# A change to a kernel

A Trainium2 kernel in raw Bass. Each change is traced through the code before it is run; then its result is given, and at the end why.

## The inputs

From the reference program:

~~~python
kernel_name = 'mk_vit_tower_d1_tok_img768_r4_a4e7ed'
~~~

The reference program's inputs, by name, type and shape:

~~~text
x: float32 [16, 3, 64, 64]
L0_tok_W0: float32 [64, 48]
L0_tok_b0: float32 [64]
L0_tok_W1: float32 [64, 192]
L0_tok_b1: float32 [64]
L0_tok_W2: float32 [64, 768]
L0_tok_b2: float32 [64]
L0_tok_Wf: float32 [192, 192]
L0_tok_bf: float32 [192]
L0_tok_idx0: int32 [4096]
L0_tok_idx1: int32 [1024]
L0_tok_idx2: int32 [256]
L0_attn_w_qkv: float32 [192, 576]
L0_attn_w_out: float32 [192, 192]
L0_attn_b_out: float32 [192]
L0_attn_ln_g: float32 [192]
L0_attn_ln_b: float32 [192]
L0_ffn_Wr: float32 [16, 192]
L0_ffn_W1: float32 [16, 192, 768]
L0_ffn_b1: float32 [16, 768]
L0_ffn_W2: float32 [16, 768, 192]
L0_ffn_b2: float32 [16, 192]
~~~

## The kernel

This version passes the check below. Parts that the changes do not touch are left out, as marked.

~~~python
import concourse.bass as bass
from concourse import mybir
from contextlib import ExitStack
def vit_tower(nc, x0, x1, x2, w0t, w1t, w2t, b012, wft, bf, idx0, idx1, idx2, w_qkv, w_out, b_out, ln_g, ln_b,
              wrt, ew1, eb1, ew2, eb2, c_ident, c_tri, c_interp1, c_interp2, c_iota, out):
    fp32, bf16, i32, u32 = mybir.dt.float32, mybir.dt.bfloat16, mybir.dt.int32, mybir.dt.uint32
    ALU, ACT, AX = mybir.AluOpType, mybir.ActivationFunctionType, mybir.AxisListType
    ds = bass.ds
    P = 128
    B, T, E = out.shape
    TT = T // P
    NT = B * TT
    GP = 16
    C0, C1, C2 = (a.shape[1] // B for a in (x0, x1, x2))
    T1, T2 = idx1.shape[0] // GP, idx2.shape[0] // GP
    EM = w0t.shape[1]
    KH = E // 2
    HD, HEADS = 16, E // 16
    U, HU = 4, HEADS // 4
# ... lines 20 to 26 left out
    X0, X1, X2 = GP * C0, GP * C1, GP * C2
    QC = 2 * E // P
    STAGE = (slice(0, 2), slice(2, QC))
    RUNS = {0: ((0, 0, P), (1, 0, E - P), (1, E - P, P)), 1: ((2, 0, P),)}
    NX1, NX2 = X1 // KH, X2 // P
    G1, B2 = GP // NX1, P // T2
    assert X0 + T2 + T1 == P
# ... lines 34 to 54 left out
    o2_d = nc.dram_tensor("level2_rows", (B * T2, E), fp32).ap()
    qk_d = nc.dram_tensor("qk_parts", (2, 2, NPART, E, T), bf16).ap()
# ... lines 57 to 63 left out
    with ctx:
        def sb(name, shape, dt=fp32):
            return ctx.enter_context(nc.sbuf_tensor(name, shape, dt))
        def ps(name, shape):
            return ctx.enter_context(nc.psum_tensor(name, shape, fp32))
        def sem(name):
            return ctx.enter_context(nc.semaphore(name))
        ident = sb("ident", [P, P])
        ident16 = sb("ident16", [P, P], bf16)
        tri = sb("tri", [P, P])
        tri16 = sb("tri16", [P, P], bf16)
        ones16 = sb("ones16", [P, P], bf16)
        ones = sb("ones", [P, P])
        mhalf = sb("mhalf", [P, TT])
        epsc = sb("epsc", [P, TT])
        warm = sb("warm", [P, 1])
        w0s = sb("w0s", [X0, EM])
        w1s = sb("w1s", [KH, NX1, EM])
        w2s = sb("w2s", [P, NX2, EM])
        wf = sb("wf", [EM, 3, E])
        bcol = sb("bcol", [EM, 3])
        brep = sb("brep", [EM, 3, P])
# ... lines 86 to 94 stand in the diff
        lng_b = sb("lng_b", [P, E])
        lnb_b = sb("lnb_b", [P, E])
        i0 = sb("i0", [P, TT, GP], i32)
        i1 = sb("i1", [P, T1 * GP // P], i32)
        i2 = sb("i2", [P, T2 * GP // P], i32)
        n_shared, n_pixels = 17800, 5840
        shared = sb("shared", [P, n_shared])
        pixels = sb("pixels", [P, n_pixels])
        def carve(memory, size):
            at = [0]
            def part(shape, dt=fp32):
                n = 1
                for d in shape[1:]:
                    n *= d
                if dt == bf16:
                    n //= 2
                a = memory[0:shape[0], at[0]:at[0] + n]
                at[0] += n
# ... lines 113 to 122 left out
        g2 = early_pixels([P, T2 * GP // P, B * C2])
        g1r = early_pixels([P, T1 * GP // P, B * C1])
        g0 = early_pixels([P, TT, GP, B * C0])
        g1 = carve(pixels, n_pixels)([T1, GP, B * C1])
        hrow = carve(pixels, n_pixels)([P, B, E])
# ... lines 128 to 135 left out
        qk = early([P, NPART, QC, T], bf16)
        qkr = early([P, QC, T])
        qs, ks = [early([KM, HEADS, T], bf16)], [early([KM, HEADS, T], bf16)]
        x2r = early([P, B // B2, X2])
# ... lines 140 to 143 left out
        qs.append(early([KM, HEADS, T], bf16))
        ks.append(early([KM, HEADS, T], bf16))
        pT = early([P, HEADS, 2 * T])
        N_QK1 = NPART * QC * T // 2 + QC * T + HEADS * T
        N_X2 = B // B2 * (2 * X2 + E) + 2 * TOPK * TT + 2 * PR
        v = [sb(f"v{p}", [P, TT, HEADS, 2 * HD]) for p in range(2)]
        negmax = sb("negmax", [P, TT, HEADS])
        nmr = sb("nmr", [P, 2, TT, HH])
        nm = sb("nm", [P, 2, TT, NPART, HH], bf16)
        nmT = sb("nmT", [NPART * HH, 2, T], bf16)
        x1T_ = [sb("x1T", [KH, 2, T])]
        LIVE = 2 * T + TT * (2 * NE + 16 + TOPK) + TT * NE // 2 + TOPK * TT * (2 * NE + 1)
        over_x2 = carve(shared, N_QK1 + N_X2)
        over_x2([P, N_QK1 + N_X2 - LIVE])
        x1T_.append(over_x2([KH, 2, T]))
        lm = over_x2([P, TT, NE + 8])
        ls = over_x2([P, TT, NE + TOPK])
        ix = over_x2([P, TT, 8], u32)
        hot = over_x2([P, TOPK, TT, NE])
        cnt = over_x2([P, TT, NE], bf16)
        prod = over_x2([P, TOPK, TT, NE])
# ... lines 165 to 173 stand in the diff
        on = sb("on", [P, TT, HEADS, HD])
        onT = sb("onT", [KH + 1, 2 * T])
        yb = sb("yb", [P, TT, E])
        st2 = sb("st2", [P, TT, 6])
        mv2 = sb("mv2", [P, TT, 2])
        rs2 = sb("rs2", [P, TT])
        var2 = sb("var2", [P, TT])
        yn = sb("yn", [P, TT, E])
        yg = sb("yg", [P, TT, E])
        yl = sb("yl", [P, TT, E])
        st3 = sb("st3", [P, TT, 6])
        mv3 = sb("mv3", [P, TT, 2])
        rs3 = sb("rs3", [P, TT])
        var3 = sb("var3", [P, TT])
        xr = [sb(f"xr{p}", [P, TT, TOPK, RW]) for p in range(2)]
        padt = sb("padt", [P, PR, RW])
        x2T = sb("x2T", [KH, 2 * T])
        ex = sb("ex", [P, NT, NE + TOPK])
# ... lines 192 to 257 left out
        BK = ps("BK", [P, 8, 512])
        S, ST, M0, M1 = BK[:, 0:HU, :], BK[:, HU:2 * HU, :], BK[:, 6, :], BK[:, 7, :]
        def own_bank(n, which):
            return which == 1 and isinstance(n, int) and n == 0
        H = [[BK[:, b + c // HC, c % HC * P:(c % HC + 1) * P] for c in range(FC)] for b in (0, 6, 4)]
        LO, HI = slice(0, RT), slice(RT, P)
        XT = BK[:, 2:4, 0:P].rearrange("p h (s t) -> p h s t", s=2)
        Y = [BK[:, 4 + h, 0:E] for h in range(2)]
        def hidden(t):
            if t < NEARLY:
                return H[2 if t == 1 else 0]
            return H[(t - NEARLY + 1) % 2]
        names = ("ld_const ld_fold ld_idx0 ld_idx1 ld_idx2 ga0 ga1 ga2 dve_init pool_init act_xs "
                 "pe_xT pe_h pe_x1T pe_q pe_k pe_v pe_s pe_nmT pe_st pe_pv "
                 "pe_oT pe_onT pe_yat pe_x2T pe_lg act_xT act_x1T act_q act_k act_nmT act_exp "
                 "act_oT act_onT act_x2T dve_max pool_nmp pool_nm dve_on dve_rden act_h dve_st1 dve_mv1 dve_x1 dve_q dve_k pool_q3 pool_k3 act_q2 act_k2 act_v "
                 "act_yb dve_st2 dve_mv2 dve_yn dve_st3 dve_mv3 dve_x2 dve_lg dve_pick dve_ls dve_cnt dve_pr dve_adr act_ex pe_rk act_xc dve_ln pool_vid st_id0 st_id1 pool_rs1 pool_rs2 pool_rs3 "
                 "pe_wT act_wT pe_wf act_wf dve_wf dve_g1 dve_b pe_x2T_ act_x2T_ pe_o2 dve_o2 st_o2 ld_x2 ld_o2 pe_x1T_ act_x1T_ pe_o1 act_o1 st_g2 st_g1 ld_g1 st_qA0 st_qA1 st_qB0 st_qB1 ld_qk0 ld_qk1 ld_mx0 ld_mx1 pool_var1 pool_var2 pool_var3 pool_ln pool_h2 pool_r "
                 "r_dve r_diagd pe_row pe_tot r_tab r_early "
                 "m_x0 m_x1 m_x2 m_x3 m_wa0 m_wa1 m_wa2 m_wb0 m_wb1 m_wb2 m_f0 m_f1 m_f2 m_f3 m_tr m_xT m_s1 m_gelu m_s2 m_y "
                 "m_sc0 m_sc1 m_sc2 m_sc3 ld_p0 ld_p1 ld_p2 ld_p3 ld_p4 ld_p5 ld_p6 ld_p7 c_first c_out "
# ... lines 279 to 285 stand in the diff
            def present(i):
                return lambda d: 0 <= i + d < B
            def everywhere(d):
                return True
            for i in range(-high, first):
                step(i, i % 2, present(i))
            with eng.Fori(1, B // 2 - 2) as k:
                step(2 * k + first - 2, first % 2, everywhere)
                step(2 * k + first - 1, 1 - first % 2, everywhere)
            for i in range(first + B - 6, LAST if drain else B - low):
                step(i, i % 2, present(i))
            if drain:
                drain()
        def apart(eng):
            eng.wait_ge(s["ld_const"], n_const)
        def half(i, p):
            return (i - p) // 2
        def wait_prev(eng, which, count):
            if not (isinstance(count, int) and count <= 0):
                eng.wait_ge(which, count)
# ... lines 306 to 385 left out
        def early_total(pe):
            nc.tensor.matmul(M0[:, TT * (E + NE):TT * (E + NE) + NE], ones16[:, :], cum[:, SEEN % 2, 0, :], start=True, stop=True) \
# ... lines 388 to 458 left out
        def late_across(act, t):
# ... lines 460 to 463 left out
            nc.scalar.activation(xtT[p][:, 0:2, :].rearrange("p s (h t) -> p s h t", h=2),
                                 XT[:, :, :, :].rearrange("p h s t -> p s h t"), ACT.Copy)
            nc.scalar.activation(xtT[p][LO, 2, :].rearrange("p (h t) -> p h t", h=2), XT[HI, :, 1, :], ACT.Copy)
            nc.scalar.activation(xtT[p][HI, 2, :].rearrange("p (h t) -> p h t", h=2), XT[LO, :, 0, :], ACT.Copy) \
                .then_inc(s["m_xT"], 1)
        def late_copied(act, t):
# ... lines 470 to 472 left out
            nc.scalar.activation(ysum[r][:, :], Y[0], ACT.Copy).then_inc(s["m_y"], 1)
# ... lines 474 to 517 left out
        def early_counts(dve):
            dve.wait_ge(s["pe_tot"], 1)
            nc.vector.tensor_scalar(seen_i[:, PAD:], M0[:, TT * (E + NE):TT * (E + NE) + NE], float(-P), None, ALU.add) \
                .then_inc(s["r_early"], 1)
        every = run_f[1][:, PAD:].unsqueeze(1).to_broadcast([P, NEARLY, NE])
# ... lines 523 to 527 left out
        def early_entries(dve):
            V = nc.vector
            V.tensor_scalar(seen_g[:, :], seen_i[:, PAD:], float(-P), float(SEG), ALU.mult, ALU.add)
            then(dve, V.tensor_tensor(seen_le[:, :, :], every, early_place[:, :].unsqueeze(2).to_broadcast([P, NEARLY, NE]),
                                      ALU.is_le))
            V.tensor_tensor(seen_st[:, :, :], seen_le[:, :, :], seen_g[:, :].unsqueeze(1).to_broadcast([P, NEARLY, NE]),
# ... lines 534 to 651 left out
                if t + 5 < NTILE:
                    t_fetch(pool, t + 5)
                t_place(pool, t)
        @block.sync
        def _(sp):
            sp.dma_start(i2[:, :], idx2.rearrange("(p c) -> p c", p=P)).then_inc(s["ld_idx2"], 16)
            sp.dma_start(i1[:, :], idx1.rearrange("(p c) -> p c", p=P)).then_inc(s["ld_idx1"], 16)
            sp.dma_start(i0[:, :, :], idx0.rearrange("(c p g) -> p c g", c=TT, g=GP)).then_inc(s["ld_idx0"], 16)
            fold_inputs = [
                (ident[:, :], c_ident),
                (w2s[:, :, :], w2t.rearrange("(c p) e -> p c e", p=P)),
                (w1s[:, :, :], w1t.rearrange("(c p) e -> p c e", p=KH)),
                (w0s[:, :], w0t),
                (wf[:, :, :], wft.rearrange("(l e) n -> e l n", l=3)),
                *((bcol[:, l:l + 1], b012[l * EM:(l + 1) * EM, :]) for l in range(3)),
                (b1r[:, :], eb1),
            ]
            for dst, src in fold_inputs:
# ... lines 670 to 676 stand in the diff
                (tri[:, :], c_tri), (iota[:, :], c_iota),
                (wo[0:KH, :, :], w_out.rearrange("(c p) n -> p c n", p=KH)),
                (wo[KH:KH + 1, 1, :], b_out.rearrange("(a n) -> a n", a=1)),
                (wr[:, :, :], wrt.rearrange("(c p) n -> p c n", p=KH)),
                (lng_b[:, :], ln_g.partition_broadcast(P)),
                (lnb_b[:, :], ln_b.partition_broadcast(P)),
            ]
            for dst, src in before_rows:
                sp.dma_start(dst, src).then_inc(s["ld_const"], 16)
            def a_mx(m, p, v):
                sp.wait_ge(s["act_nmT"], 2 * m + v + 1)
                sp.dma_start(qs[p][KS:KM, v * HH:(v + 1) * HH, :], nmT[:, v, :]).then_inc(s[f"ld_mx{v}"], 16)
            def st_qk(n, p, which):
                apart(sp)
                sp.wait_ge(s["pool_k3" if which else "pool_q3"], n + 1)
                for c, lo, hi in RUNS[which]:
                    at, w = (c * P + lo) % E, (c * P + lo) // E
                    sp.dma_start(qk_d[p, w][:, at:at + hi - lo, :].rearrange("b r t -> r b t"), qk[lo:hi, :, c, :]) \
# ... lines 695 to 722 left out
                if on(0):
                    a_mx(i, p, 1)
            by_image = g2_d.rearrange("b (p c) n -> c p b n", p=P)
            rows = g2_d.rearrange("(k b) (t g) n -> k (b t) (g n)", b=B2, g=GP)
            sp.wait_ge(s["ga2"], 16 * (T2 * GP // P))
            for c in range(T2 * GP // P):
                sp.dma_start(by_image[c], g2[:, c, :].rearrange("p (b n) -> p b n", n=C2)).then_inc(s["st_g2"], 16)
            for dst, src in behind_rows:
                sp.dma_start(dst, src).then_inc(s["ld_const"], 16)
            sp.wait_ge(s["st_g2"], 16 * (T2 * GP // P))
            for k in range(B // B2):
                sp.dma_start(x2r[:, k, :], rows[k]).then_inc(s["ld_x2"], 16)
            sp.wait_ge(s["ga1"], 16 * (T1 * GP // P))
            sp.dma_start(g1_d.rearrange("(p c) n -> p c n", p=P), g1r[:, :, :]).then_inc(s["st_g1"], 16)
            sp.wait_ge(s["st_g1"], 16)
            sp.dma_start(g1[:, :, :], g1_d.rearrange("(t g) n -> t g n", g=GP)).then_inc(s["ld_g1"], 16)
            sp.wait_ge(s["dve_o2"], 1)
# ... lines 740 to 746 stand in the diff
        def _(pe):
            pe.wait_ge(s["ld_fold"], n_fold)
            def transpose(dst, src, n):
                return nc.tensor.matmul(dst, src, ident[0:n, 0:n], start=True, stop=True, is_transpose=True)
            def fold():
                flat = BK[:, 0:2, :].rearrange("p b n -> p (b n)")
                for c in range(NX2):
                    transpose(flat[0:EM, c * P:(c + 1) * P], w2s[:, c, :], P)
                for c in range(NX1):
                    transpose(flat[0:EM, X2 + c * KH:X2 + (c + 1) * KH], w1s[:, c, :], KH)
                transpose(flat[0:EM, X2 + X1:X2 + X1 + X0], w0s[:, :], X0).then_inc(s["pe_wT"], 1)
                pe.wait_ge(s["act_wT"], 1)
                for c in range(NX2):
                    nc.tensor.matmul(BK[:, 2 + c // 2, c % 2 * E:(c % 2 + 1) * E], wT[:, c * P:(c + 1) * P], wf[:, 2, :],
                                     start=True, stop=True)
# ... lines 762 to 768 stand in the diff
                for c in range(FC):
                    last = transpose(BK[:, 7, c * NE:(c + 1) * NE], b1r[:, c * P:(c + 1) * P], NE)
                last.then_inc(s["pe_wf"], 1)
            def level2():
                pe.wait_ge(s["ld_x2"], 16 * (B // B2))
                pe.wait_ge(s["act_wf"], 1)
                for k in range(B // B2):
                    for c in range(NX2):
                        at = k * NX2 + c
                        last = transpose(BK[:, at // 4, at % 4 * P:(at % 4 + 1) * P], x2r[:, k, c * P:(c + 1) * P], P)
# ... lines 779 to 789 stand in the diff
                    for c in range(NX2):
                        last = nc.tensor.matmul(BK[:, 7, k * E:(k + 1) * E], x2Ts[:, k, c, :], w2f[:, c, :],
                                                start=(c == 0), stop=(c == NX2 - 1))
                last.then_inc(s["pe_o2"], 1)
# ... lines 794 to 808 stand in the diff
            def f_xT(n):
# ... lines 810 to 819 stand in the diff
                pe.wait_ge(s["dve_x1"], n + 1)
                for c in range(2):
                    for t in range(TT):
                        last = transpose(M0[0:KH, (c * TT + t) * P:(c * TT + t + 1) * P],
                                         xn1[:, t, c * KH:(c + 1) * KH], P)
                last.then_inc(s["pe_x1T"], 1)
            def f_qk(n, p, which, free, done):
                pe.wait_ge(s["act_x1T"] if own_bank(n, which) else free, n + 1)
                dst = M1 if own_bank(n, which) else M0
                for c in range(QC)[STAGE[which]]:
                    for k in range(2):
                        last = nc.tensor.matmul(dst[:, c % 2 * T:(c % 2 + 1) * T], wqkv[:, k, c * P:(c + 1) * P],
                                                x1T_[p][:, k, :], start=(k == 0), stop=(k == 1))
                last.then_inc(done, 1)
            def f_v(n, p):
                pe.wait_ge(s["act_x1T"], n + 1)
                for t in range(TT):
                    for c in range(2):
                        last = nc.tensor.matmul(M0[:, t * E:(t + 1) * E], x1T_[p][:, c, t * P:(t + 1) * P],
                                                wqkv[:, c, 2 * E:3 * E], start=(c == 0), stop=(c == 1))
                last.then_inc(s["pe_v"], 1)
            def a_s(i, p, u):
# ... lines 842 to 844 left out
                for t in range(TT):
                    for a in range(HU):
                        h = HU * u + a
                        last = nc.tensor.matmul(S[:, a, t * T:(t + 1) * T], qs[p][0:KS, h, t * P:(t + 1) * P],
# ... lines 849 to 857 left out
            def a_st(i, p, u, dst=ST, free=0):
# ... lines 859 to 861 left out
                for t in range(TT):
                    for a in range(HU):
                        h = HU * u + a
                        last = nc.tensor.matmul(dst[:, a, t * T:(t + 1) * T], ks[p][:, h, t * P:(t + 1) * P],
                                                qs[p][:, h, :], start=True, stop=True)
                last.then_inc(s["pe_st"], 1)
            def a_pv(i, p, g, dst=M1):
# ... lines 869 to 871 left out
                for t in range(TT):
                    for a in range(GU):
                        last = nc.tensor.matmul(dst[32 * a:32 * a + 32, 0:T], v[p][:, t, GU * g + a, :],
                                                pT[:, GU * g + a, t * T:(t + 1) * T],
# ... lines 876 to 885 left out
            def b_onT(j, dst=M1):
                pe.wait_ge(s["dve_on"], TT * j + TT)
                for c in range(2):
                    for t in range(TT):
                        f = on[:, t, :, :].rearrange("p h d -> p (h d)")
                        last = transpose(dst[0:KH, (c * TT + t) * P:(c * TT + t + 1) * P],
                                         f[:, c * KH:(c + 1) * KH], P)
                last.then_inc(s["pe_onT"], 1)
            def b_y(j):
                pe.wait_ge(s["act_onT"], j + 1)
                for t in range(TT):
                    for c in range(2):
                        last = nc.tensor.matmul(M1[:, t * E:(t + 1) * E],
                                                onT[0:KH + c, (c * TT + t) * P:(c * TT + t + 1) * P], wo[0:KH + c, c, :],
                                                start=(c == 0), stop=(c == 1))
                last.then_inc(s["pe_yat"], 1)
            def b_x2T(j, dst=M1):
                pe.wait_ge(s["dve_x2"], j + 1)
                for c in range(2):
                    for t in range(TT):
                        last = transpose(dst[0:KH, (c * TT + t) * P:(c * TT + t + 1) * P],
                                         x2c[:, t, c * KH:(c + 1) * KH], P)
                last.then_inc(s["pe_x2T"], 1)
            def b_lg(j, dst=M0):
# ... lines 910 to 916 left out
            def b_rank(j, p):
                pe.wait_ge(s["dve_cnt"], j + 1)
                f = slice(TT * E, TT * E + TT * NE)
                nc.tensor.matmul(M0[:, f], tri16[:, :], cnt[:, :, :].rearrange("p t e -> p (t e)"), start=True, stop=False)
                nc.tensor.matmul(M0[:, f], ones16[:, :], cum[:, p, :, :].rearrange("p t e -> p (t e)"),
                                 start=False, stop=True).then_inc(s["pe_rk"], 1)
            def step(i, p, on):
# ... lines 924 to 963 left out
                if on(3):
                    pe.wait_ge(s["act_xs"], i + 4)
                if on(-1):
                    b_y(i - 1)
                if on(3):
                    apart(pe)
                    if on(-3):
                        pe.wait_ge(s["dve_pr"], i - 2)
                    elif on(2):
                        wait_prev(pe, s["dve_q" if own_bank(i + 2, 1) else "dve_k"], i + 3)
                    f_xT(i + 3)
                if on(0):
                    a_st(i, p, 2)
                    if on(-1):
                        pe.wait_ge(s["act_yb"], i)
                    else:
                        pe.wait_ge(s["act_nmT"], 2 * i + 2)
# ... lines 981 to 987 stand in the diff
                if on(-2):
                    if on(0):
                        pe.wait_ge(s["act_oT"], G * i + 1)
                    elif on(-1):
                        pe.wait_ge(s["act_yb"], i)
                    else:
                        pe.wait_ge(s["act_x2T"], i - 2)
                    b_x2T(i - 2)
                if on(1):
                    if on(3):
                        pe.wait_ge(s["act_h"], i + 4)
                    else:
                        pe.wait_ge(s["dve_pr"], i - 2)
                    if isinstance(i, int) and i == SEEN + 2:
                        pe.wait_ge(s["r_early"], 1)
                    f_v(i + 1, q)
                    if on(-2):
# ... lines 1005 to 1031 left out
            def drain():
# ... lines 1033 to 1048 left out
                a_pv(j, p, 0, M0)
# ... lines 1050 to 1053 left out
                a_pv(j, p, 1, BK[:, HU + 1, :])
                a_pv(j, p, 2, BK[:, HU + 2, :])
# ... lines 1056 to 1063 left out
                b_oT(j, 1, M0)
# ... lines 1065 to 1096 left out
                t_down(pe, 6)
                for t in (8, 9):
                    t_up(pe, t)
                    t_rows(pe, t + 1)
                    t_down(pe, t - 1)
                t_up(pe, 10)
                t_rows(pe, 11)
                table_rows(pe)
                t_down(pe, 9)
                t_up(pe, 11)
                t_rows(pe, 12)
                t_down(pe, 10)
                for t in range(12, NEARLY):
                    t_up(pe, t)
                    t_rows(pe, t + 1)
                    t_down(pe, t - 1)
            fold()
            level2()
# ... lines 1115 to 1121 stand in the diff
        def _(act):
            def copies():
                act.wait_ge(s["pe_wT"], 1)
                nc.scalar.activation(wT[:, :], BK[0:EM, 0:2, :].rearrange("p b n -> p (b n)")[:, 0:X2 + X1 + X0],
                                     ACT.Copy).then_inc(s["act_wT"], 1)
                act.wait_ge(s["pe_wf"], 1)
                nc.scalar.activation(w2f[:, :, :].rearrange("p (b c) e -> p b c e", c=2),
                                     BK[:, 2:5, 0:2 * E].rearrange("p b (c e) -> p b c e", e=E), ACT.Copy)
                nc.scalar.activation(w1f[:, :, :], BK[0:KH, 5, 0:2 * E].rearrange("p (c e) -> p c e", e=E), ACT.Copy) \
                    .then_inc(s["act_wf"], 1)
                nc.scalar.activation(b1T[:, :, :], BK[:, 7, 0:FC * NE].rearrange("p (c e) -> p e c", e=NE), ACT.Copy) \
                    .then_inc(s["act_wf"], 1)
                act.wait_ge(s["pe_x2T_"], 1)
                nc.scalar.activation(x2Ts[:, :, :, :].rearrange("p k c t -> p (k c t)"),
                                     BK[:, 0:3, :].rearrange("p b n -> p (b n)"), ACT.Copy).then_inc(s["act_x2T_"], 1)
                act.wait_ge(s["act_wf"], 2)
                nc.scalar.dma_start(bias_d[:, :, 0:FC].rearrange("e p c -> p e c"), b1T[:, :, :]).then_inc(s["st_bias"], 16)
                nc.scalar.dma_start(bias_d[:, :, FC:FC + E], eb2.unsqueeze(1).to_broadcast([NE, P, E])) \
                    .then_inc(s["st_bias"], 16)
# ... lines 1141 to 1155 stand in the diff
                nc.scalar.activation(x1T_[p][:, :, :].rearrange("p c t -> p (c t)"), M0[0:KH, :], ACT.Copy) \
                    .then_inc(s["act_x1T"], 1)
            def f_qk(n, p, which, ready, done):
                act.wait_ge(ready, n + 1)
                wait_prev(act, s[f"st_q{'B' if which else 'A'}{1 - p}"], (16 if which else 48) * half(n + 1, 1 - p))
                part = qk[:, 0, STAGE[which], :]
                src = M1 if own_bank(n, which) else M0
                nc.scalar.activation(part, src[:, 0:part.shape[1] * T].rearrange("p (c t) -> p c t", t=T), ACT.Copy) \
                    .then_inc(done, 1)
            def f_qk2(n, which, ready, done):
                act.wait_ge(ready, n + 1)
                c = STAGE[which]
                nc.scalar.activation(qk[:, 1, c, :], qkr[:, c, :], ACT.Copy).then_inc(done, 1)
            def f_v(n, p):
                act.wait_ge(s["pe_v"], n + 1)
                wait_prev(act, s["pe_pv"], G * (n - 1))
                nc.scalar.activation(v[p][:, :, :, 0:HD],
                                     M0[:, 0:TT * E].rearrange("p (t h d) -> p t h d", t=TT, d=HD), ACT.Copy) \
                    .then_inc(s["act_v"], 1)
            def a_nmT(i, v):
                act.wait_ge(s["pe_nmT"], 2 * i + v + 1)
                wait_prev(act, s[f"ld_mx{v}"], 16 * i)
                nc.scalar.activation(nmT[:, v, :], M1[0:NPART * HH, 0:T], ACT.Copy).then_inc(s["act_nmT"], 1)
            def a_exp(i, u, src=ST):
# ... lines 1180 to 1182 left out
                wait_prev(act, s["pe_pv"], G * (i - 1) + (HU * u + HU - 1) // GU + 1)
                nc.scalar.activation(pT[:, HU * u:HU * u + HU, :], src[:, :, :], ACT.Exp).then_inc(s["act_exp"], 1)
            def a_oT(i, u, src=M1):
# ... lines 1186 to 1188 left out
                nc.scalar.activation(oT[:, u, :], src[:, 0:T], ACT.Copy).then_inc(s["act_oT"], 1)
            def b_onT(j, src=M1):
                act.wait_ge(s["pe_onT"], j + 1)
                wait_prev(act, s["pe_yat"], j)
                nc.scalar.activation(onT[0:KH, :], src[0:KH, :], ACT.Copy).then_inc(s["act_onT"], 1)
            def b_x2T(j, src=M1):
                act.wait_ge(s["pe_x2T"], j + 1)
                wait_prev(act, s["pe_lg"], j)
                nc.scalar.activation(x2T[:, :], src[0:KH, :], ACT.Copy).then_inc(s["act_x2T"], 1)
            def f_xs(n):
                wait_prev(act, s["pe_xT"], n)
                nc.scalar.activation(xs0[:, :, :, :].rearrange("p t g c -> p (t g) c"),
                                     g0[:, :, :, ds(n * C0, C0)].rearrange("p t g c -> p (t g) c"), ACT.Copy) \
                    .then_inc(s["act_xs"], 1)
            def f_h(n):
                act.wait_ge(s["pe_h"], n + 1)
                nc.scalar.activation(hr[:, ds(TT * n, TT), :], M0[:, 0:TT * E].rearrange("p (t e) -> p t e", e=E), ACT.Copy) \
                    .then_inc(s["act_h"], 1)
            def b_yb(j):
                act.wait_ge(s["pe_yat"], j + 1)
                wait_prev(act, s["dve_yn"], j)
                nc.scalar.activation(yb[:, :, :], M1[:, 0:TT * E].rearrange("p (t e) -> p t e", e=E), ACT.Copy) \
# ... lines 1211 to 1214 left out
            def b_xc(j, p):
                act.wait_ge(s[f"st_id{p}"], 16 * TOPK * TT * half(j, p) + 16)
                act.wait_ge(s["dve_x2"], j + 1)
                nc.scalar.activation(xr[p][:, :, :, 0:E], x2c[:, :, :].unsqueeze(2).to_broadcast([P, TT, TOPK, E]), ACT.Copy) \
                    .then_inc(s["act_xc"], 1)
            def step(i, p, on):
# ... lines 1221 to 1229 left out
                if on(2):
                    f_qk(i + 2, p, 0, s["pe_q"], s["act_q"])
                if on(-3):
                    b_ex(i - 3)
                if on(0):
                    a_exp(i, 0)
                if on(2):
                    f_qk2(i + 2, 0, s["dve_q"], s["act_q2"])
                    f_qk(i + 2, p, 1, s["pe_k"], s["act_k"])
                if on(-1):
                    b_onT(i - 1)
                if on(-3):
                    b_xc(i - 3, q)
                if on(0):
                    a_exp(i, 3)
                if on(2):
                    f_qk2(i + 2, 1, s["dve_k"], s["act_k2"])
# ... lines 1247 to 1253 stand in the diff
                if on(3):
                    f_h(i + 3)
                if on(-2):
                    b_x2T(i - 2)
                if on(1):
                    a_nmT(i + 1, 0)
                    f_v(i + 1, q)
                if on(0):
                    a_oT(i, 1)
                    a_oT(i, 2)
            def drain():
                j, k, l, m = LAST, LAST - 1, LAST - 2, LAST - 3
                a_nmT(j, 1)
                a_exp(j, 1)
                b_ex(m)
                a_exp(j, 0, S)
                a_exp(j, 3)
# ... lines 1271 to 1274 left out
                a_oT(j, 0, M0)
                nc.scalar.activation(warm[:, :], epsc[:, 0:1], ACT.Gelu)
                b_x2T(l)
                a_oT(j, 1, BK[:, HU + 1, :])
                a_oT(j, 2, BK[:, HU + 2, :])
# ... lines 1280 to 1302 left out
            act.wait_ge(s["ld_const"], n_const)
# ... lines 1304 to 1307 left out
        def _(dve):
# ... lines 1309 to 1312 left out
            nc.vector.memset(onT[KH:KH + 1, :], 1.0)
# ... lines 1314 to 1316 left out
            dve.wait_ge(s["ld_fold"], n_fold)
# ... lines 1318 to 1326 left out
            dve.wait_ge(s["ld_const"], n_const)
# ... lines 1328 to 1343 left out
            def lanes():
                made = [0]
                def then(ins):
                    made[0] += 1
                    ins.then_inc(s["dve_lane"], 1)
                    dve.wait_ge(s["dve_lane"], made[0])
                third, rest, at, tail, off = lane
                V = nc.vector
                dve.wait_ge(s["dve_init"], 5)
                then(V.tensor_scalar(lane_i[0][:, :], pid[:, :], float(BY3), None, ALU.mult))
                then(V.tensor_scalar(lane_i[1][:, :], lane_i[0][:, :], SHIFT, None, ALU.arith_shift_right))
                then(V.tensor_copy(third[:, :], lane_i[1][:, :]))
                then(V.scalar_tensor_tensor(rest[:, :], third[:, :], -3.0, pid[:, :], ALU.mult, ALU.add))
                then(V.scalar_tensor_tensor(at[:, :], rest[:, :], float(NLANE), third[:, :], ALU.mult, ALU.add))
                V.tensor_scalar(tail[:, :], pid[:, :], float(3 * NLANE), None, ALU.is_ge)
                then(V.tensor_tensor(off[:, :], pid[:, :], at[:, :], ALU.subtract))
                then(V.scalar_tensor_tensor(place_of[:, :], off[:, :], tail[:, 0:1], at[:, :], ALU.mult, ALU.add))
# ... lines 1361 to 1374 stand in the diff
                .then_inc(s["dve_o2"], 1)
            def norm_stats(src, st, mv, done_st, done_mv, n):
                for t in range(TT):
                    last = nc.vector.bn_stats(st[:, t, :], src(t))
                last.then_inc(done_st, 1)
                apart(dve)
                dve.wait_ge(done_st, n + 1)
                for t in range(TT):
                    last = nc.vector.bn_aggr(mv[:, t, :], st[:, t, :])
                last.then_inc(done_mv, 1)
            def normalize(dst, src, mv, rs):
                for t in range(TT):
                    last = nc.vector.tensor_scalar(dst(t), src(t), mv[:, t, 0:1], rs[:, t:t + 1],
                                                   ALU.subtract, ALU.mult)
                return last
            def f_hst(n):
                apart(dve)
# ... lines 1392 to 1400 left out
            def f_qk(n, which, ready, done):
# ... lines 1402 to 1404 left out
                src = M1 if own_bank(n, which) else M0
                nc.vector.scalar_tensor_tensor(qkr[:, c, :], src[:, 0:part.shape[1] * T].rearrange("p (c t) -> p c t", t=T),
                                               1.0, part, ALU.mult, ALU.subtract).then_inc(done, 1)
            def a_max(i, u):
# ... lines 1409 to 1411 left out
                nc.vector.tensor_reduce(negmax[:, :, HU * u:HU * u + HU].rearrange("p t h -> p h t"),
                                        S[:, :, :].rearrange("p a (t k) -> p a t k", t=TT), AX.X, ALU.max,
                                        negate=True).then_inc(s["dve_max"], 1)
            def b_on(j, t, src=M1):
# ... lines 1416 to 1421 left out
                nc.vector.tensor_tensor(on[:, t, :, :], m[:, :, 0:HD],
                                        rden[:, t, :].unsqueeze(2).to_broadcast([P, HEADS, HD]), ALU.mult) \
# ... lines 1424 to 1445 left out
            def b_lg(j, src=M0):
# ... lines 1447 to 1450 left out
            def b_top(j, dst=None):
# ... lines 1452 to 1458 left out
                nc.vector.tensor_tensor(away, lm[:, :, 0:NE + TOPK],
                                        lm[:, :, NE:NE + 1].to_broadcast([P, TT, NE + TOPK]), ALU.subtract) \
# ... lines 1461 to 1465 left out
            def b_count(j, p):
                dve.wait_ge(s["dve_pick"], 5 * j + 2)
                for k in range(TOPK):
                    last = nc.vector.tensor_tensor(hot[:, k, :, :], iota[:, 0:NE].unsqueeze(1).to_broadcast([P, TT, NE]),
                                                   ix[:, :, k:k + 1].to_broadcast([P, TT, NE]), ALU.is_equal)
# ... lines 1471 to 1479 left out
            def b_adr(j, p):
                dve.wait_ge(s["pe_rk"], j + 1)
                rank = M0[:, TT * E:TT * E + TT * NE].rearrange("p (t e) -> p t e", e=NE)
                nc.vector.tensor_tensor(prod[:, :, :, :], hot[:, :, :, :],
                                        rank.unsqueeze(1).to_broadcast([P, TOPK, TT, NE]), ALU.mult) \
# ... lines 1485 to 1539 left out
            def ln_own(j):
# ... lines 1541 to 1543 left out
                nc.vector.tensor_tensor(yg[:, :, :], yn[:, :, :], lng_b[:, :].unsqueeze(1).to_broadcast([P, TT, E]),
                                        ALU.mult).then_inc(s["dve_ln"], 1)
                dve.wait_ge(s["dve_ln"], 1)
                nc.vector.tensor_tensor(yl[:, :, :], yg[:, :, :], lnb_b[:, :].unsqueeze(1).to_broadcast([P, TT, E]),
# ... lines 1548 to 1550 left out
            def drain():
# ... lines 1552 to 1578 left out
                b_on(j, 1, M0)
# ... lines 1580 to 1627 left out
        def _(pool):
# ... lines 1629 to 1643 left out
            for c in range(T2 * GP // P):
                nc.gpsimd.indirect_dma_start(g2[:, c, :], None, x2,
                                             bass.IndirectOffsetOnAxis(i2[:, c:c + 1], 0)).then_inc(s["ga2"], 16)
            pool.wait_ge(s["ld_idx1"], 16)
            for c in range(T1 * GP // P):
                nc.gpsimd.indirect_dma_start(g1r[:, c, :], None, x1,
                                             bass.IndirectOffsetOnAxis(i1[:, c:c + 1], 0)).then_inc(s["ga1"], 16)
            pool.wait_ge(s["ld_idx0"], 16)
            for c in range(TT):
                for g in range(GP):
                    at = c * GP + g
                    if at == 9:
                        pool.wait_ge(s["act_wf"], 2)
                        pool.wait_ge(s["dve_wf"], 1)
                    if at == 12:
                        pool.wait_ge(s["act_x2T_"], 1)
                    if at == 17:
                        pool.wait_ge(s["dve_g1"], 1)
                    if at == 20:
                        pool.wait_ge(s["act_x1T_"], 1)
# ... lines 1664 to 1670 stand in the diff
            pool.wait_ge(s["dve_init"], 5)
            nc.gpsimd.dma_start(slot_d[0:NE * SEG, :].rearrange("(e s) c -> e s c", e=NE)[:, 0:P, :]
                                .rearrange("e (b r) c -> e b (r c)", r=PR),
                                padt[:, :, :].rearrange("p r c -> p (r c)")).then_inc(s["st_id0"], 16)
            nc.gpsimd.dma_start(slot_d[NE * SEG:NE * SEG + P * PR, :].rearrange("(p r) c -> p (r c)", r=PR),
                                padt2[:, :, :].rearrange("p r c -> p (r c)")).then_inc(s["st_id1"], 16)
            def rsqrt(rs, mv, var, ready, free, added, done, n):
                pool.wait_ge(ready, n + 1)
                wait_prev(pool, free, n)
                nc.gpsimd.tensor_tensor(var[:, :], mv[:, :, 1], epsc[:, :], ALU.add).then_inc(added, 1)
                pool.wait_ge(added, n + 1)
                nc.gpsimd.tensor_tensor(rs[:, :], var[:, :], mhalf[:, :], ALU.pow).then_inc(done, 1)
            def f_qk3(n, which, ready, done):
                pool.wait_ge(ready, n + 1)
                c = STAGE[which]
                nc.gpsimd.tensor_tensor(qk[:, 2, c, :], qkr[:, c, :], qk[:, 1, c, :], ALU.subtract).then_inc(done, 1)
            def a_nm(i, v):
                pool.wait_ge(s["dve_max"], U * i + 2 * v + 2)
# ... lines 1689 to 1699 left out
            def ln(j):
                hj = hr[:, ds(TT * j, TT), :]
                pool.wait_ge(s["dve_yn"], j + 1)
                nc.gpsimd.tensor_tensor(yg[:, :, :], yn[:, :, :], lng_b[:, :].unsqueeze(1).to_broadcast([P, TT, E]),
                                        ALU.mult).then_inc(s["pool_ln"], 1)
                pool.wait_ge(s["pool_ln"], 2 * j + 1)
                nc.gpsimd.tensor_tensor(yl[:, :, :], yg[:, :, :], lnb_b[:, :].unsqueeze(1).to_broadcast([P, TT, E]),
# ... lines 1707 to 1821 left out
def kernel(**inputs):
# ... lines 1823 to 1828 left out
    B, C, H, _ = x.shape
    T, P = 256, 128
# ... lines 1831 to 1837 left out
    arrays = {
        "x0": patches(1), "x1": patches(2), "x2": patches(4),
        "w0t": a[k + "W0"].T, "w1t": a[k + "W1"].T, "w2t": a[k + "W2"].T,
        "b012": np.concatenate([a[k + "b0"], a[k + "b1"], a[k + "b2"]])[:, None],
        "wft": a[k + "Wf"].T, "bf": a[k + "bf"][None, :],
        "idx0": a[k + "idx0"], "idx1": a[k + "idx1"], "idx2": a[k + "idx2"],
        "w_qkv": w_qkv, "w_out": a["L0_attn_w_out"], "b_out": a["L0_attn_b_out"],
        "ln_g": a["L0_attn_ln_g"], "ln_b": a["L0_attn_ln_b"], "wrt": a["L0_ffn_Wr"].T,
        "ew1": a["L0_ffn_W1"], "eb1": a["L0_ffn_b1"], "ew2": a["L0_ffn_W2"], "eb2": a["L0_ffn_b2"],
        "c_ident": np.eye(P, dtype=np.float32), "c_tri": np.triu(np.ones((P, P), np.float32), 1),
        "c_interp1": _interpolation(a[k + "idx1"].size // 16, T),
        "c_interp2": _interpolation(a[k + "idx2"].size // 16, T),
# ... lines 1850 to 1855 left out
    args.append(nc.dram_tensor("out", (B, T, 192), mybir.dt.float32, kind="ExternalOutput").ap())
# ... lines 1857 to 1859 left out
~~~

## The check

Each version is built for the chip and then run in the instruction-level simulator with its race detector on. The run must end, and the outputs must be finite and agree with the reference within bounds. A version can fail by a data race, a semaphore race, a deadlock, NaN or inf, wrong values, a read of memory that it has not written, or a refusal by the build. The simulator fills memory that was never written with NaN and refuses most reads of bytes that still belong to an earlier tile. The race detector takes semaphore waits and drains, with what follows from them, as order. Queue order serves between TensorE's matmuls and transposes, except in the row-tile case below; on another engine it does not order a compute instruction's write after an earlier compute instruction's read, whatever the distance. It also counts as data races, when nothing orders them, two engines on one PSUM bank and 32-partition quadrant, reads included; two matmuls from different row tiles of one tiling mode into one bank and quadrant; and two Pool instructions in which different Q7 cores both read or both write the same 16 partitions, the cores being counted from each operand's start partition. A wait on an engine's compute instruction covers its earlier compute instructions. Most reads of SBUF or PSUM bytes last written under another tensor's name are refused, padding included.

## Change 1, to the kernel above

~~~diff
--- before.py
+++ after.py
@@ -86,9 +86,13 @@
         bf_b = sb("bf_b", [P, E])
         wT = sb("wT", [EM, X2 + X1 + X0])
         w1f = sb("w1f", [KH, NX1, E])
-        w0f = sb("w0f", [X0, E])
+        w0f = sb("w0f", [P, E])
         hbias = sb("hbias", [P, E])
-        hl = sb("hl", [P, T])
+        HF = P // 2
+        hl = [sb(f"hl{p}", [P, T]) for p in range(2)]
+        LV1 = [slice(p * HF, p * HF + T1) for p in range(2)]
+        LV0 = [slice((1 - p) * HF, (1 - p) * HF + X0) for p in range(2)]
+        LV2 = [slice((1 - p) * HF + X0, (1 - p) * HF + X0 + T2) for p in range(2)]
         wqkv = sb("wqkv", [KH, 2, 3 * E])
         wo = sb("wo", [KH + 1, 2, E])
         wr = sb("wr", [KH, 2, NE])
@@ -165,9 +169,9 @@
         rks = over_x2([P, TOPK, TT])
         under_qs = carve(shared, n_shared)
         under_qs([P, N_QK1 + N_X2])
-        g1t = under_qs([T1, B, X1])
+        g1t = under_qs([P, B // 2, X1])
         padt2 = under_qs([P, PR, RW])
-        x1Ts = under_qs([KH, B, NX1, T1])
+        x1Ts = under_qs([KH, B // 2, NX1, P])
         w2f = sb("w2f", [P, NX2, E])
         oT = sb("oT", [P, G, T])
         rden = sb("rden", [P, TT, HEADS])
@@ -279,7 +283,7 @@
                  "out_done dve_lane st_bias m_b0 m_b1 m_b2 r_hot").split()
         s = {n: sem(n) for n in names}
         N_QK = 16 * (NPART + len(KPART))
-        n_fold, n_const = 16 * 9, 16 * 11
+        n_fold, n_const = 16 * 9, 16 * 13
         block = ctx.enter_context(nc.Block())
         LAST, DEFER = B - 1, 3
         def over_images(eng, step, low, high, first, drain=None):
@@ -670,7 +674,7 @@
                 sp.dma_start(dst, src).then_inc(s["ld_fold"], 16)
             before_rows = [
                 (bf_b[:, :], bf.rearrange("a n -> (a n)").partition_broadcast(P)),
-                (hl[X0:X0 + T2, :], c_interp2), (hl[X0 + T2:P, :], c_interp1),
+                *((hl[p][LV2[p], :], c_interp2) for p in range(2)), *((hl[p][LV1[p], :], c_interp1) for p in range(2)),
             ]
             behind_rows = [
                 (wqkv[:, :, :], w_qkv.rearrange("(c p) n -> p c n", p=KH)),
@@ -740,7 +744,9 @@
             sp.dma_start(o2_d.rearrange("(k q) e -> q k e", q=P), o2s[:, :, :]).then_inc(s["st_o2"], 16)
             sp.wait_ge(s["st_o2"], 16)
             sp.wait_ge(s["dve_g1"], 1)
-            sp.dma_start(hrow[X0:X0 + T2, :, :], o2_d.rearrange("(b t) e -> t b e", t=T2)).then_inc(s["ld_o2"], 16)
+            for p in range(2):
+                sp.dma_start(hrow[LV2[p], p::2, :], o2_d.rearrange("(k a t) e -> a t k e", a=2, t=T2)[p]) \
+                    .then_inc(s["ld_o2"], 16)
             over_images(sp, step, 0, 1, 3)
             moe_loads(sp)
         @block.tensor
@@ -762,7 +768,8 @@
                 for c in range(NX1):
                     at = X2 + c * KH
                     nc.tensor.matmul(BK[0:KH, 5, c * E:(c + 1) * E], wT[:, at:at + KH], wf[:, 1, :], start=True, stop=True)
-                nc.tensor.matmul(BK[0:X0, 6, 0:E], wT[:, X2 + X1:X2 + X1 + X0], wf[:, 0, :], start=True, stop=True)
+                for p in range(2):
+                    nc.tensor.matmul(BK[LV0[p], 6, 0:E], wT[:, X2 + X1:X2 + X1 + X0], wf[:, 0, :], start=True, stop=True)
                 pe.wait_ge(s["dve_b"], 1)
                 for l in range(3):
                     last = nc.tensor.matmul(BK[:, 6, E:2 * E], brep[:, l, :], wf[:, l, :], start=(l == 0), stop=(l == 2))
@@ -779,11 +786,11 @@
                 last.then_inc(s["pe_x2T_"], 1)
                 pe.wait_ge(s["dve_wf"], 1)
                 pe.wait_ge(s["dve_g1"], 1)
-                for b in range(B):
+                for b in range(B // 2):
                     for c in range(NX1):
                         at = b * NX1 + c
-                        last = transpose(BK[0:KH, 3 + at // 8, at % 8 * T1:(at % 8 + 1) * T1],
-                                         g1t[:, b, c * KH:(c + 1) * KH], T1)
+                        last = transpose(BK[0:KH, 3 + at // 4, at % 4 * P:(at % 4 + 1) * P],
+                                         g1t[:, b, c * KH:(c + 1) * KH], P)
                 last.then_inc(s["pe_x1T_"], 1)
                 pe.wait_ge(s["act_x2T_"], 1)
                 for k in range(B // B2):
@@ -794,15 +801,15 @@
             def level1():
                 pe.wait_ge(s["act_x1T_"], 1)
                 pe.wait_ge(s["dve_o2"], 1)
-                for b in range(B):
+                for b in range(B // 2):
                     for c in range(NX1):
-                        last = nc.tensor.matmul(BK[P - T1:P, b // 2, b % 2 * E:(b % 2 + 1) * E], x1Ts[:, b, c, :],
+                        last = nc.tensor.matmul(BK[:, b // 2, b % 2 * E:(b % 2 + 1) * E], x1Ts[:, b, c, :],
                                                 w1f[:, c, :], start=(c == 0), stop=(c == NX1 - 1))
                     if b % 2:
                         last.then_inc(s["pe_o1"], 1)
-                pe.wait_ge(s["act_o1"], B // 2)
+                pe.wait_ge(s["act_o1"], B // 4)
                 pe.wait_ge(s["dve_wf"], 2)
-                pe.wait_ge(s["ld_o2"], 16)
+                pe.wait_ge(s["ld_o2"], 32)
             def keep(n):
                 for _ in range(n):
                     nc.tensor.matmul(ST[:, 0, 0:E], ident[:, :], lng_b[:, :], start=True, stop=True)
@@ -810,10 +817,10 @@
                 for c in range(TT):
                     last = transpose(M0[0:X0, c * P:(c + 1) * P], xs0[:, c, :, :].rearrange("p g c -> p (g c)"), P)
                 last.then_inc(s["pe_xT"], 1)
-            def f_h(n):
+            def f_h(n, p):
                 pe.wait_ge(s["act_xT"], n + 1)
                 for c in range(TT):
-                    last = nc.tensor.matmul(M0[:, c * E:(c + 1) * E], hl[:, c * P:(c + 1) * P],
+                    last = nc.tensor.matmul(M0[:, c * E:(c + 1) * E], hl[p][:, c * P:(c + 1) * P],
                                             hrow[:, ds(n, 1), :].rearrange("p a e -> p (a e)"), start=True, stop=True)
                 last.then_inc(s["pe_h"], 1)
             def f_x1T(n):
@@ -981,7 +988,7 @@
                     a_pv(i, p, 0)
                 filling(at3=1, at2=1)
                 if on(3):
-                    f_h(i + 3)
+                    f_h(i + 3, q)
                 filling(at3=9, at2=8)
                 if on(1):
                     a_s(i + 1, q, 2)
@@ -1115,7 +1122,6 @@
             level1()
             pe.wait_ge(s["ld_const"], n_const)
             pe.wait_ge(s["dve_init"], 4)
-            pe.wait_ge(s["act_o1"], HU + 1)
             over_images(pe, step, -3, 3, 3, drain)
             moe_tensor(pe)
         @block.scalar
@@ -1141,15 +1147,16 @@
                 act.wait_ge(s["pe_x1T_"], 1)
                 nc.scalar.activation(x1Ts[:, :, :, :].rearrange("p b c t -> p (b c t)"),
                                      BK[0:KH, 3:7, :].rearrange("p b n -> p (b n)"), ACT.Copy).then_inc(s["act_x1T_"], 1)
-                for b in range(B // 2):
+                for b in range(B // 4):
                     act.wait_ge(s["pe_o1"], b + 1)
-                    nc.scalar.activation(hrow[P - T1:P, 2 * b:2 * b + 2, :],
-                                         BK[P - T1:P, b, 0:2 * E].rearrange("p (k e) -> p k e", e=E), ACT.Copy) \
-                        .then_inc(s["act_o1"], 1)
-            def f_xT(n):
+                    for p in range(2):
+                        last = nc.scalar.activation(hrow[LV1[p], 4 * b + p:4 * b + p + 3:2, :],
+                                                    BK[LV1[p], b, 0:2 * E].rearrange("p (k e) -> p k e", e=E), ACT.Copy)
+                    last.then_inc(s["act_o1"], 1)
+            def f_xT(n, p):
                 act.wait_ge(s["pe_xT"], n + 1)
-                wait_prev(act, s["pe_h"], n)
-                nc.scalar.activation(hl[0:X0, :], M0[0:X0, 0:T], ACT.Copy).then_inc(s["act_xT"], 1)
+                wait_prev(act, s["pe_h"], n - 1)
+                nc.scalar.activation(hl[p][LV0[p], :], M0[0:X0, 0:T], ACT.Copy).then_inc(s["act_xT"], 1)
             def f_x1T(n, p):
                 act.wait_ge(s["pe_x1T"], n + 1)
                 wait_prev(act, s["pe_v"], n - 1)
@@ -1247,7 +1254,7 @@
                 if on(-1):
                     b_yb(i - 1)
                 if on(3):
-                    f_xT(i + 3)
+                    f_xT(i + 3, q)
                 if on(0):
                     a_exp(i, 2)
                     a_oT(i, 0)
@@ -1361,14 +1368,19 @@
             lanes()
             dve.wait_ge(s["pe_wf"], 1)
             nc.vector.tensor_tensor(hbias[:, :], BK[:, 6, E:2 * E], bf_b[:, :], ALU.add)
-            nc.vector.tensor_copy(w0f[:, :], BK[0:X0, 6, 0:E]).then_inc(s["dve_wf"], 1)
+            for p in range(2):
+                last = nc.vector.tensor_copy(w0f[LV0[p], :], BK[LV0[p], 6, 0:E])
+            last.then_inc(s["dve_wf"], 1)
             dve.wait_ge(s["ld_g1"], 16)
-            nc.vector.tensor_copy(g1t[:, :, :].rearrange("t b (g c) -> t b g c", c=C1),
-                                  g1[:, :, :].rearrange("t g (b c) -> t b g c", c=C1)).then_inc(s["dve_g1"], 1)
+            for p in range(2):
+                last = nc.vector.tensor_copy(g1t[p * HF:p * HF + T1, :, :].rearrange("t k (g c) -> t k g c", c=C1),
+                                             g1[:, :, :].rearrange("t g (k a c) -> t k g a c", a=2, c=C1)[:, :, :, p, :])
+            last.then_inc(s["dve_g1"], 1)
             dve.wait_ge(s["dve_wf"], 1)
             dve.wait_ge(s["dve_g1"], 1)
-            nc.vector.tensor_copy(hrow[0:X0, :, :], w0f[:, :].unsqueeze(1).to_broadcast([X0, B, E])) \
-                .then_inc(s["dve_wf"], 1)
+            for p in range(2):
+                last = nc.vector.tensor_copy(hrow[LV0[p], p::2, :], w0f[LV0[p], :].unsqueeze(1).to_broadcast([X0, B // 2, E]))
+            last.then_inc(s["dve_wf"], 1)
             dve.wait_ge(s["pe_o2"], 1)
             nc.vector.tensor_tensor(o2s[:, :, :], BK[:, 7, 0:2 * E].rearrange("p (k e) -> p k e", e=E),
                                     hbias[:, :].unsqueeze(1).to_broadcast([P, B // B2, E]), ALU.add) \
@@ -1664,7 +1676,7 @@
                     if at == 24:
                         pool.wait_ge(s["dve_o2"], 1)
                     if at == 29:
-                        pool.wait_ge(s["ld_o2"], 16)
+                        pool.wait_ge(s["ld_o2"], 32)
                     nc.gpsimd.indirect_dma_start(g0[:, c, g, :], None, x0,
                                                  bass.IndirectOffsetOnAxis(i0[:, c, g:g + 1], 0)) \
                         .then_inc(s["ga0"], 16)
~~~

### Trace

1. Hunks in diff order.
- Buffers: `w0f` grows to P partitions. `hl` becomes two tensors, with slices LV1, LV0 and LV2.
- Carve: `g1t` becomes [P, B//2, X1] and `x1Ts` becomes [KH, B//2, NX1, P]. `padt2`, carved between them, moves.
- `n_const` goes from 16*11 to 16*13. `before_rows` has four `hl` loads.
- SP: two `ld_o2` DMAs into `hrow`.
- PE: two fold matmuls in bank 6; 16 wide transposes in banks 3-6; level1 in banks 0-3; `act_o1` to B//4; `ld_o2` to 32; `f_h` by parity; one `act_o1` wait removed.
- ACT: level1 evacuation by half; `f_xT` by parity with `pe_h` at n-1.
- DVE: paired copies for `w0f`, `g1t` and `hrow`.
- Pool: `ld_o2` to 32.

2. Sizes. E=192, T=256, P=128, KH=96. The copy of banks 3:7 into `x1Ts` gives B*NX1*T1 = 2048, which fits B=16, NX1=2, T1=64, with X0=48, T2=16, X1=192 and X2=768. HF=64. For p=0: LV1 0:64, LV0 64:112, LV2 112:128. For p=1: LV0 0:48, LV2 48:64, LV1 64:128. Each parity covers all 128 rows. Compute-engine operands start at 0 or 64; LV2 is reached only by DMA.

3. Do the counts agree? `before_rows` is 1+4 and `behind_rows` is 8, so 13. `ld_o2` receives 2*16 = 32, and both waits ask for 32. `act_o1` receives one per b in range(4), and level1 waits for 4. The removed wait was HU+1 = 4, already covered by level1. Closed.

4. Fold. The two matmuls write BK[64:112, 6, 0:192] and BK[0:48, 6, 0:192], with the same operand rows from partition 0, so there is one row tile. The later `brep` group uses columns 192:384 and clears bits, not data. DVE reads exactly the two written ranges after `pe_wf`, and `dve_wf` is on the second copy. `w0f` is read only in LV0 rows. Closed.

5. `g1t`. Image b=2k+a goes to partitions a*64..a*64+63 at index k. The source has three free dims [8,16,12] after the integer index, as many as before. `dve_g1` follows the second copy, and PE waits on it. Transposes: at=0 goes to bank 3 columns 0:128, at=7 to bank 4 columns 384:512, at=15 to bank 6 columns 384:512. Banks 3-5 were released by `act_wf`, bank 6 by `dve_wf`. The ACT copy moves 2048 columns into 8*2*128. Closed.

6. Level1. Pair b writes bank b//2: pairs 0,1 in bank 0, pairs 6,7 in bank 3. Banks 0-2 were read for `x2Ts` before `act_x1T_`, bank 3 by the `act_x1T_` copy itself, and bank 7 is left alone. ACT trip b=0, p=1 writes images 1,3 from partitions 64:128; b=3, p=1 writes 13,15. The data of 4b+p and 4b+2+p stand at columns 0:192 and 192:384. Correct.

7. Does `hrow` overwrite live `g1` bytes, now that level1 uses partitions 0:64? `g1` is read by the DVE copies before `dve_g1`. PE waits for `dve_o2`, later on DVE, before producing what ACT copies. SP waits for `dve_g1` before `ld_o2`. DVE waits for its own `dve_g1`. The `o2_d` view "(k a t) e -> a t k e" at [p] gives images p::2. Ordered and complete.

8. `hl` reuse. Step i uses `q` for image i+3; i=-3 has p=1, so q=0 for image 0, and in the loop i is odd first with q=0 for even i+3 (`f_v(i+1, q)` shows q is the other parity). `hl[p]` was last read by `f_h(n-2)`, whose completion makes `pe_h` n-1, as waited. M0 remains ordered by `act_xT`. Closed.

9. What did the shrinking of `g1t` move? `under_qs` starts at N_QK1+N_X2. In the `early` order, that offset is where `qs[1]` begins, as N_QK1 covers `qk`, `qkr`, `qs[0]`, `ks[0]` and N_X2 the x2 group. Then `qs[1]` takes 12*256/2 = 1536 columns, `ks[1]` 1536, and `pT` follows at 3072. Old `g1t` took 16*192 = 3072 columns on partitions 0:64, so `padt2` began exactly at `pT`. New `g1t` takes 8*192 = 1536, so `padt2`, on all 128 partitions, begins exactly at `ks[1]`. `x1Ts` is on partitions 0:96 and is finished with before the image loop.

10. Is `padt2` finished with before `ks[1]` is written? Pool reads it by `nc.gpsimd.dma_start(... padt2 ...)` with `st_id1`. The only printed wait on that semaphore is `b_xc`, `half(j, p) + 16`, first reached for j=1 at step 4. Image 1 has its K parts loaded into `ks[1]` about step 0, after `pool_k3`. Pool issues its later arithmetic after the `padt2` DMA without a printed wait; issue is not completion. The Trainium skill's DMA page says only the completion semaphore orders such transfers. The loading lines and ACT's last lines before its loop are left out; a start-up wait that protects `pT` could cover this too, but none is printed.

11. The constant rows of `ks[1]`. `a_st` contracts `ks[p][:, ...]` over KM rows with `qs`, whose rows KS:KM receive the maxima by `a_mx`. The matching `ks` rows must hold a constant, and `N_QK` counts only part loads, so they are presumably set once at start. If KS is 6*16=96, old `g1t` (0:64) could not touch those rows and `padt2` lay beyond them. Now `padt2` covers them: an early fill and the padding fill meet in the same bytes, or the fill meets the `st_id1` read. The initialising lines are left out, so the exact collision cannot be fixed.

12. Weighing. The regrouping itself is consistent in shapes, banks, counts and parity. `hl` adds 1 KiB per partition; the total cannot be formed. The one unsupported consequence is `padt2` sliding from `pT` onto `ks[1]`, with no printed wait between its DMA read and the new writers. If that faults, an unordered access to the same SBUF bytes is the likeliest first report; wrong attention or padding values are second. A left-out start-up wait on `st_id1` and a late constant fill would save it, so the forecast of a data race is moderate.

Verdict before the run: it fails with a data race (chance of passing: 45 in 100).

### Result

The version failed with a data race.

~~~text
RaceCondition: Single-core race (core 0)
WRITE(shared) without proper synchronization with prior op READ(shared) that updates st_id1 to 16, but this WRITE only waited on st_id1 >= 0. Both are SDMA packets (numbered per (queue, engine) ring, over the whole run, in the order their producers registered them): prior is packets on SWDGE queue 0 (qPoolDynamic) engines 0,1,2,3,4,5,6,7,8,9,10,11,12,13,14,15 (#43 on engine 0); current is packets on HWDGE queue of SP (qSPDynamicHW) engines 0,1,2,3,4,5,6,7,8,9,10,11,12,13,14,15 (#55 on engine 0): different DMA queues, and nothing but a waited semaphore orders packets across queues. Remedy: wait [cut]
Prior Instruction I-13216 :  PL DMACopy out=[dt.float32@slot_rows_set+14057472:[[3328, 128], [1, 3328]]] in=[dt.float32@shared_set+10024:[[17800, 128], [1, 3328]]] queue=qPoolDynamic mode=Copy oob_is_err=True cce_op=AluOpType.bypass single_packet=False ant_dge_precooked=False  update:S[st_id1]+=16
Current Instruction I-129 :  SP DMACopy wait:S[st_qB1]>=16 out=[dt.bfloat16@shared_set+20048:[[35600, 16], [1, 3072]]] in=[dt.bfloat16@qk_parts_set+442368:[[3072, 16], [1, 3072]]] queue=qSPDynamicHW mode=Copy oob_is_err=True cce_op=AluOpType.bypass single_packet=False ant_dge_precooked=True  update:S[ld_qk1]+=16
~~~

## Trying a fix

Steps 9 and 10 found it: I-13216's source at column 10024, 3328 wide, is `padt2` read by Pool's DMA; I-129's target at bf16 offset 20048 is `ks[1]`. The repair must keep `padt2` under `pT`, so the freed 1536 columns are reserved again.

~~~diff
--- before.py
+++ after.py
@@ -171,4 +171,5 @@
         under_qs([P, N_QK1 + N_X2])
         g1t = under_qs([P, B // 2, X1])
+        under_qs([P, B // 2 * X1])
         padt2 = under_qs([P, PR, RW])
         x1Ts = under_qs([KH, B // 2, NX1, P])
~~~

The reserved part is 8*192 = 1536 columns, so `padt2` and `x1Ts` return to their old offsets 11560 and 14888, ending at 16936 of 17800. No new storage or count is needed. The wide `g1t` stays inside `qs[1]`, now on rows 64:128 as well; a left-out early access there, or a fault that stopped runs never reached in the parity code, is the remaining risk. Both look unlikely. Chance of passing: 87 in 100.

The patched version passed the check.

The pass confirms that moving `padt2` off `ks[1]` removes the race, and shows no second fault behind it; the patched version was not run on a chip. The patch cures the fault. It gives up the 1536 columns that the change freed in this carve. "The repair must keep `padt2` under `pT`" is too strong: a wait of SP on `st_id1` before the `ks[1]` load would order the reported pair as well. Whether that wait alone would be enough was not run; it depends on the left-out lines that first fill `ks[1]` and `padt2`.

## Why change 1 failed

The deciding rule, in the message and in the Trainium skill's page on DMA, is that transfers on different queues are not ordered by their issue, and a waited completion semaphore orders them. Before the change no such wait was needed for this load, because `padt2` lay clear of `ks[1]`. What holds the writers of `pT` behind the padding DMA is not printed.

On a chip nothing orders the two either: a late `padt2` read would put K data into padding rows. How often that happens is not run.

The trace in hindsight. Step 9 decided it, with "`padt2`, on all 128 partitions, begins exactly at `ks[1]`"; step 10 supplied the missing wait on `st_id1`. Both hold.

Settled: SP's load, which step 10 places among left-out lines, has no wait that covers `st_id1`, so the start-up wait that step 12 allowed for does not exist for it. The regrouping in steps 2 to 8 is kept unchanged by the patched version, which passed.

Step 11 rested on unseen initialising lines and a supposed KS. The message does not report that collision, and the patched version removes the overlap of `padt2` with `ks[1]` that it depended on.

To carry over. When a part carved by a running offset changes size, recompute the start of every part carved after it, and look for what orders each access to the moved part against the users of the bytes it now shares; for DMAs on different queues a wait on the completion semaphore does.
